# A change to a kernel

A Trainium2 kernel in raw Bass. Each change is traced through the code before it is run; then its result is given, and at the end why.

## The inputs

The reference program's inputs, by name, type and shape:

~~~text
x: float32 [12500, 256]
src: int32 [200000]
dst: int32 [200000]
L0_gnn_W: float32 [256, 512]
L0_gnn_b: float32 [256]
L0_ffn_router_w: float32 [8, 256]
L0_ffn_w1: float32 [8, 256, 256]
L0_ffn_b1: float32 [8, 256]
L0_ffn_w2: float32 [8, 256, 256]
L0_ffn_b2: float32 [8, 256]
~~~

## The kernel

This version passes the check below. Parts that the changes do not touch are left out, as marked.

~~~python
import concourse.bass as bass
from concourse import mybir
from concourse.alu_op_type import AluOpType as ALU
from contextlib import ExitStack
P = 128
N = 12500
D = 256
E = 8
EDGES = 200000
T = (N + P - 1) // P
TAIL = N - (T - 1) * P
NP = T * P
CH = 125
NCH = EDGES // CH
GC = 32
NG = NCH // GC
BITS = 7
EXP0 = 16
POW0 = 4 * 6
GA = 6
H1, H2 = 4, 25
TP = H1 * H2
assert TP >= T
KEY = 16384
B = 7
NB = T // B
XT = 256
RB = 14
R = 1 << RB
assert R >= NP + XT
NT = (2 * NP + E * (XT - 1)) // XT + 1
DUMMY = NT - 2 * NP // XT
ROWS = E * R + DUMMY * XT
SCALE = 64.0
EPS = 1e-5
class Count:
    def __init__(self, eng, sem):
        self.eng, self.sem, self.base, self.n = eng, sem, 0, 0
    def start(self, base):
        self.base, self.n = base, 0
    def done(self, instruction):
        instruction.then_inc(self.sem, 1)
        self.n += 1
    def settle(self):
        self.eng.wait_ge(self.sem, self.base + self.n)
def gnn_moe(nc, x, src_cols, edge_rows, wg, bg, rw, w1, b1, w2, b2, out):
    f32, f16, bf16, i32, u16, u8 = (mybir.dt.float32, mybir.dt.float16, mybir.dt.bfloat16, mybir.dt.int32, mybir.dt.uint16,
                               mybir.dt.uint8)
    ACT = mybir.ActivationFunctionType
    AX = mybir.AxisListType
    ds = bass.ds
    SIZE = {f32: 4, i32: 4, f16: 2, bf16: 2, u16: 2}
    agg_rows = nc.dram_tensor("agg_rows", [NP + P, D], f32).ap()
    tok_rows = nc.dram_tensor("tok_rows", [ROWS, 2 * D], f16).ap()
    y_rows = nc.dram_tensor("y_rows", [NT * XT, D], f32).ap()
    ctx = ExitStack()
    with ctx:
        def sb(name, shape, dt):
            return ctx.enter_context(nc.sbuf_tensor(name, shape, dt))
        def sem(name):
            return ctx.enter_context(nc.semaphore(name))
        xs = sb("xs", [P, T, D], f32)
        w1s = sb("w1s", [P, 2, E, 2, D], f16)
        w2s = sb("w2s", [P, 2, E, 2, D], f16)
        wgs = sb("wgs", [P, 2, 2, 2 * D], f16)
        rws = sb("rws", [P, 2, E], f32)
# ... lines 67 to 108 left out
            def __init__(self):
                self.at = 0
            def take(self, shape, dt):
                n = SIZE[dt]
                for s in shape[1:]:
                    n *= s
                a = arena[0:shape[0], self.at:self.at + n].bitcast(dt)
                self.at += (n + 31) // 32 * 32
                assert self.at <= arena_bytes, self.at
                names = "abcd"[:len(shape) - 1]
                if len(names) > 1:
                    a = a.rearrange(f"p ({' '.join(names)}) -> p {' '.join(names)}",
                                    **{k: s for k, s in zip(names, shape[1:])})
                return a
# ... lines 123 to 140 left out
        xl = one.take([P, 2, D], f16)
        pb = one.take([P, 2, D], f32)
        sf = one.take([P, 2, D], f32)
        wst = one.take([P, 2, D], f32)
        onesh = one.take([P, P], f16)
        brow = one.take([P, D], f16)
        bpart = xn[0:1, :, :].rearrange("p a d -> p (a d)").bitcast(f16)[:, 0:3 * D].rearrange("p (n d) -> p n d", d=D)
        brest = pb[0:1, 0, :]
        two = Arena()
        er = two.take([P, 2, B, 2 * CH], i32)
# ... lines 151 to 169 left out
        r7 = three.take([P, 8, B], f32)
        sidx = three.take([P, 2, 2, B], i32)
        pidx = three.take([P, 2, B], i32)
        four = Arena()
        xd = four.take([P, 2, 2, 2 * D], f16)
        xT = four.take([P, 2, 2, 2, XT], f16)
        h32 = four.take([P, 2, 2, XT], f32)
        hh = four.take([P, 2, 2, XT], f16)
        hl = four.take([P, 2, 2, XT], f16)
        yb = four.take([P, 2, 2, D], f32)
        four.at = (max(three.at, four.at) + 31) // 32 * 32
        tge = four.take([P, NT, E], f32)
        which = four.take([P, 2 * T], i32)
        whichf = four.take([P, 2 * T], f32)
        chosen = four.take([P, 2 * T, E], f32)
        b2s = four.take([P, E, D], f32)
        five = Arena()
        yg = five.take([P, 2, 2, B, D], f32)
        bank = [ctx.enter_context(nc.psum_tensor(f"bank{i}", [P, 512], f32)) for i in range(8)]
        s_src, s_small, s_wg = sem("s_src"), sem("s_small"), sem("s_wg")
        s_x = [sem(f"s_x{i}") for i in range(NB // 2)]
        s_wst = sem("s_wst")
        w_prep = sem("w_prep")
        zeroed, iota_ready, consts_ready = sem("zeroed"), sem("iota_ready"), sem("consts_ready")
        pool_done, vec_done = sem("pool_done"), sem("vec_done")
        passed, turn = sem("passed"), sem("turn")
        std_ready, ln_ready, var_ready = sem("std_ready"), sem("ln_ready"), sem("var_ready")
        onehots_ready, onehots_used, last_ready, last_taken = (sem("onehots_ready"), sem("onehots_used"),
                                                               sem("last_ready"), sem("last_taken"))
        xn_ready, xt_ready, xh_ready, xl_ready = sem("xn_ready"), sem("xt_ready"), sem("xh_ready"), sem("xl_ready")
        g_ready, self_added, agg_copied, self_copied = (sem("g_ready"), sem("self_added"), sem("agg_copied"),
                                                        sem("self_copied"))
        brow_zeroed, bparts_ready, s_brows, s_b2 = sem("brow_zeroed"), sem("bparts_ready"), sem("s_brows"), sem("s_b2")
        agg_stored = [sem("agg_stored0"), sem("agg_stored1")]
        s_brow = sem("s_brow")
        cid_ready, scaled, x32_ready = sem("cid_ready"), sem("scaled"), sem("x32_ready")
        er_full = [sem("er_full0"), sem("er_full1")]
        gat_ready = sem("gat_ready")
        consts3_ready = sem("consts3_ready")
        pidx_ready = sem("pidx_ready")
        pg_full = [sem("pg_full0"), sem("pg_full1")]
        pg_used = sem("pg_used")
        t_ready, tt_ready, ttc_ready, lg_ready = sem("t_ready"), sem("tt_ready"), sem("ttc_ready"), sem("lg_ready")
# ... lines 213 to 229 left out
        def tokens(a, t, n):
            return a[ds(t * P, n * P), :].rearrange("(s p) d -> p s d", p=P)
        @block.sync
        def _(sp):
            sp.dma_start(srcs, src_cols).then_inc(s_src, 16)
            sp.dma_start(bgs[:, :], bg.rearrange("(a d) -> a d", a=1).broadcast_to([P, D])).then_inc(s_small, 16)
            sp.dma_start(wgf, wg).then_inc(s_wg, 16)
            for c in range(len(s_x)):
                n = x_chunk if c < len(s_x) - 1 else x_chunk - 1
                sp.dma_start(xs[:, c * x_chunk:c * x_chunk + n, :], tokens(x, c * x_chunk, n)).then_inc(s_x[c], 16)
            sp.wait_ge(zeroed, 1)
            sp.dma_start(xs[0:TAIL, T - 1, :], x[(T - 1) * P:N, :]).then_inc(s_x[-1], 16)
            sp.dma_start(rws[:, :, :].rearrange("p a e -> p (a e)"), rw).then_inc(s_small, 16)
            sp.dma_start(b1s[:, :, :].rearrange("p a e -> p (a e)"), b1).then_inc(s_small, 16)
            sp.wait_ge(s_small, 48)
            sp.dma_start(agg_rows[NP:NP + P, :], bgs[:, :]).then_inc(s_brow, 16)
            sp.wait_ge(zt_ready, 1)
            for j in range(DUMMY):
                sp.dma_start(tok_rows[E * R + j * XT:E * R + (j + 1) * XT, :].rearrange("(h p) d -> p h d", p=P),
                             zt[:, :, :]).then_inc(dummies_stored, 16)
            sp.wait_ge(brow_zeroed, 1)
            sp.wait_ge(bparts_ready, 1)
            for n in range(3):
                sp.dma_start(brow[n:n + 1, :], bpart[:, n, :]).then_inc(s_brows, 16)
            def load_weight(w, e, u, k):
                if u >= 1:
                    sp.wait_ge(w_prep, u)
                sp.dma_start(wst, w[e, :, :].rearrange("(c k) f -> k c f", k=P)).then_inc(s_wst, 16)
            def store_agg(i):
                for k in range(2):
                    sp.wait_ge(agg_copied, 2 * i + k + 1)
                    sp.dma_start(agg_rows[ds((2 * i + k) * P, P), :], pb[:, k, :]).then_inc(agg_stored[k], 16)
            for u in range(2 * E):
                load_weight(w1 if u < E else w2, u % E, u, u % 2)
                store_agg(u)
            with sp.Fori(2 * E, T // 2) as i:
                store_agg(i)
            sp.wait_ge(zrow_ready, 1)
            sp.dma_start(b2s.rearrange("p a e -> p (a e)"),
                         b2.rearrange("e d -> (e d)").rearrange("(a n) -> a n", a=1).broadcast_to([P, E * D])
                         ).then_inc(s_b2, 16)
            sp.wait_ge(dummies_stored, 16 * DUMMY)
            for k in range(2):
                sp.wait_ge(scattered[k], 16 * 2 * B * (NB // 2))
            for e in range(E):
                row = sp.value_load(zrow[0:1, e:e + 1], min_val=0, max_val=E * R - XT)
                sp.dma_start(tok_rows[ds(row, XT), :].rearrange("(h p) d -> p h d", p=P),
                             zt[:, :, :]).then_inc(zeros_stored, 16)
            sp.wait_ge(zeros_stored, 16 * E)
            sp.wait_ge(tab_ready, 1)
            def load_tile(j, k):
                row = sp.value_load(tab[0:1, 1, ds(j, 1)], min_val=0, max_val=ROWS - XT)
                sp.dma_start(xd[:, k, :, :],
                             tok_rows[ds(row, XT), :].rearrange("(h p) d -> p h d", p=P)).then_inc(xd_full[k], 16)
            def store_tile(j, k):
                sp.wait_ge(y_taken, j + 1)
                sp.dma_start(y_rows[ds(j * XT, XT), :].rearrange("(h p) d -> p h d", p=P),
                             yb[:, k, :, :]).then_inc(y_stored[k], 16)
            for j in range(2):
                load_tile(j, j)
            for j in range(2):
                sp.wait_ge(xt4_ready, j + 1)
                load_tile(j + 2, j)
            with sp.Fori(0, NT // 2 - 2) as i:
                for k in range(2):
                    sp.wait_ge(xt4_ready, 2 * i + k + 3)
# ... lines 296 to 299 left out
            for k in range(2):
                sp.wait_ge(y_stored[k], 16 * (NT // 2))
            sp.sem_inc(experts_done, 1)
            with sp.Fori(0, NB - 1) as b:
                sp.wait_ge(out_ready, b + 1)
                sp.dma_start(tokens(out, b * B, B), xs[:, ds(b * B, B), :]).then_inc(s_out, 16)
# ... lines 306 to 310 left out
        def _(pool):
            did = Count(pool, pool_done)
            gp = nc.gpsimd
            gp.iota(iota, [[1, P], [0, 2]], 0, 0, allow_small_or_imprecise_dtypes=True).then_inc(iota_ready, 1)
            gp.memset(brow, 0.0).then_inc(brow_zeroed, 1)
            for j in range(GC):
                gp.memset(weigh[:, j // 2, :, j % 2], 2.0 ** (BITS * j + EXP0 - 127)).then_inc(iota_ready, 1)
            gp.memset(zt[:, :, :], 0.0).then_inc(zt_ready, 1)
            gp.memset(onesh, 1.0).then_inc(consts_ready, 1)
            did.done(gp.iota(pow2[:, :].bitcast(f32), [[1, NG]], POW0 // 4, 0, allow_small_or_imprecise_dtypes=True))
            gp.memset(xs[:, T - 1, :], 0.0).then_inc(zeroed, 1)
            gp.memset(one8[:, :], 1.0).then_inc(consts_ready, 1)
            gp.memset(zcol[:, :], 0.0).then_inc(consts_ready, 1)
            gp.memset(eps[:, :], EPS).then_inc(iota_ready, 1)
            gp.iota(nid[:, :], [[P, T]], 0, 1, allow_small_or_imprecise_dtypes=True).then_inc(consts_ready, 1)
            did.done(gp.memset(ident[:, :], 0.0))
            did.done(gp.memset(identh[:, :], 0.0))
            did.settle()
            gp.tensor_scalar(pow2[:, :], pow2[:, :].bitcast(f32), float(4 << 23), None, ALU.mult).then_inc(consts_ready, 1)
            for m in (ident, identh):
                gp.affine_select(out=m[:, :], in_=m[:, :], compare_op=ALU.not_equal, fill=1.0, base=0,
                                 pattern=[[-1, P]], channel_multiplier=1).then_inc(consts_ready, 1)
            def prepare_weight(ws, e, u, k):
                pool.wait_ge(s_wst, 16 * (u + 1))
                did.done(gp.tensor_scalar(wst, wst, SCALE, None, ALU.mult))
                did.settle()
                did.done(gp.tensor_copy(ws[:, 0, e, :, :], wst))
                did.settle()
                gp.tensor_tensor(ws[:, 1, e, :, :], wst, ws[:, 0, e, :, :], ALU.subtract).then_inc(w_prep, 1)
            def low_tokens(i, first):
                for k in range(2):
                    pool.wait_ge(x32_ready, 2 * i + k + 1)
                    if not first:
                        pool.wait_ge(g_ready, 2 * i + k - 1)
                    gp.tensor_tensor(xl[:, k, :], x32[:, k, :], xh[:, k, :], ALU.subtract).then_inc(xl_ready, 1)
            def add_self(i):
                for k in range(2):
                    pool.wait_ge(self_copied, 2 * i + k + 1)
                    xt_ = xs[:, ds(2 * i + k, 1), :].rearrange("p a d -> p (a d)")
                    gp.tensor_tensor(xt_, xt_, sf[:, k, :], ALU.add).then_inc(self_added, 1)
            gp.iota(kcode, [[KEY, CH]], KEY, 0, allow_small_or_imprecise_dtypes=True).then_inc(consts3_ready, 1)
            did.done(gp.memset(tri, 1.0))
            gp.memset(ones, 1.0).then_inc(consts3_ready, 1)
            gp.memset(msk, 0.0).then_inc(consts3_ready, 1)
            gp.memset(zero8, 0.0).then_inc(consts3_ready, 1)
            gp.iota(rank, [[-1, E]], E, 0, allow_small_or_imprecise_dtypes=True).then_inc(consts3_ready, 1)
            gp.iota(eoff, [[R, E]], 0, 0, allow_small_or_imprecise_dtypes=True).then_inc(consts3_ready, 1)
            did.settle()
            gp.affine_select(out=tri, in_=tri, compare_op=ALU.is_gt, fill=0.0, base=0,
                             pattern=[[1, P]], channel_multiplier=-1).then_inc(consts3_ready, 1)
            pool.wait_ge(s_small, 48)
            low_tokens(0, True)
            for u in range(2 * E):
                add_self(u)
                low_tokens(u + 1, False)
                prepare_weight(w1s if u < E else w2s, u % E, u, u % 2)
            with pool.Fori(2 * E, T // 2 - 1) as i:
                add_self(i)
                low_tokens(i + 1, False)
            add_self(T // 2 - 1)
            pool.wait_ge(cid_ready, 1)
            def gather_edges(b, k):
                pool.wait_ge(cid_ready, b + 2)
                pool.sem_inc(turn, 1)
                for s in range(B):
                    gp.indirect_dma_start(er[:, k, s, :], None, edge_rows,
                                          bass.IndirectOffsetOnAxis(cst[:, k, s:s + 1], 0)).then_inc(er_full[k], 16)
            with pool.Fori(0, NB // 2) as i:
                for k in range(2):
                    gather_edges(2 * i + k, k)
            pool.wait_ge(gat_ready, 1)
            for k in range(2):
                pool.wait_ge(agg_stored[k], 16 * (T // 2))
            pool.wait_ge(s_brow, 16)
            def gather_agg(b, k):
                pool.wait_ge(pidx_ready, b + 1)
                pool.sem_inc(turn, 1)
                for s in range(B):
                    gp.indirect_dma_start(pg[:, k, s, :], None, agg_rows,
                                          bass.IndirectOffsetOnAxis(pidx[:, k, s:s + 1], 0)).then_inc(pg_full[k], 16)
            def scatter_tokens(b, k):
                pool.wait_ge(sidx_ready, b + 1)
                pool.sem_inc(turn, 1)
                for s in range(B):
                    for r in range(2):
                        gp.indirect_dma_start(tok_rows, bass.IndirectOffsetOnAxis(sidx[:, k, r, s:s + 1], 0),
                                              thl[:, k, s, :], None).then_inc(scattered[k], 16)
            gather_agg(0, 0)
            with pool.Fori(0, NB // 2 - 1) as i:
                gather_agg(2 * i + 1, 1)
                scatter_tokens(2 * i, 0)
# ... lines 402 to 405 left out
            scatter_tokens(NB - 1, 1)
            pool.wait_ge(experts_done, 1)
            def gather_results(b, k):
                pool.wait_ge(yidx_ready, b + 1)
                pool.sem_inc(turn, 1)
                for s in range(B):
                    for r in range(2):
                        gp.indirect_dma_start(yg[:, k, r, s, :], None, y_rows,
                                              bass.IndirectOffsetOnAxis(yidx[:, k, r, s:s + 1], 0)
                                              ).then_inc(yg_full[k], 16)
            with pool.Fori(0, NB // 2) as i:
                for k in range(2):
                    gather_results(2 * i + k, k)
        @block.scalar
        def _(act):
            sc = nc.scalar
            act.wait_ge(var_ready, 1)
            act.wait_ge(iota_ready, 2 + GC)
            sc.activation(rstd[:, :], mv[:, :, 1], ACT.Sqrt, bias=eps[:, :]).then_inc(std_ready, 1)
            act.wait_ge(ln_ready, 1)
            act.wait_ge(s_brows, 48)
            def normalise(i):
                for k in range(2):
                    t = 2 * i + k
                    sc.activation(xn[:, k, :], xs[:, ds(t, 1), :].rearrange("p a d -> p (a d)"), ACT.Identity,
                                  bias=nmr[:, ds(t, 1)], scale=rstd[:, ds(t, 1)]).then_inc(xn_ready, 1)
            def take_transposed(i, first):
                for k in range(2):
                    act.wait_ge(xt_ready, 2 * i + k + 1)
                    sc.activation(xh[:, k, :], bank[k][:, 0:D], ACT.Copy).then_inc(xh_ready, 1)
                    if not first:
                        act.wait_ge(xl_ready, 2 * i + k - 1)
                    sc.activation(x32[:, k, :], bank[k][:, 0:D], ACT.Copy).then_inc(x32_ready, 1)
            def take_products(i, first):
                for k in range(2):
                    act.wait_ge(g_ready, 2 * i + k + 1)
                    if not first:
                        act.wait_ge(agg_stored[k], 16 * i)
                    sc.activation(pb[:, k, :], bank[5 + k][:, 0:D], ACT.Copy,
                                  scale=1.0 / SCALE).then_inc(agg_copied, 1)
                    if not first:
                        act.wait_ge(self_added, 2 * i + k - 1)
                    sc.activation(sf[:, k, :], bank[2 + k][:, 0:D], ACT.Copy,
                                  scale=1.0 / SCALE).then_inc(self_copied, 1)
            def scale_group(g):
                act.wait_ge(last_taken, g + 1)
                v = vbuf[:, ds(g, 1), :].rearrange("p a t -> p (a t)")
                sc.activation(v.bitcast(bf16), v, ACT.Copy, scale=pow2[:, ds(g, 1)].bitcast(f32)).then_inc(scaled, 1)
            def pair_step(i, first):
                normalise(i + 1)
                take_products(i, first)
                take_transposed(i + 1, False)
                scale_group(i)
            normalise(0)
            take_transposed(0, True)
            pair_step(0, True)
            with act.Fori(1, T // 2 - 1) as i:
                pair_step(i, False)
            take_products(T // 2 - 1, False)
            for g in range(T // 2 - 1, NG):
                scale_group(g)
            def token_batch(b, k):
                act.wait_ge(var_ready, b + 2)
                sc.activation(rstd[:, ds(b * B, B)], mv[:, ds(b * B, B), 1], ACT.Sqrt,
                              bias=eps[:, :]).then_inc(std_ready, 1)
                act.wait_ge(ln_ready, b + 2)
                for s in range(B):
                    t = b * B + s
                    sc.activation(t32[:, s, :], xs[:, ds(t, 1), :].rearrange("p a d -> p (a d)"), ACT.Identity,
                                  bias=nmr[:, ds(t, 1)], scale=rstd[:, ds(t, 1)]).then_inc(t_ready, 1)
                for s in range(B):
                    act.wait_ge(tt_ready, b * B + s + 1)
                    sc.activation(tT[:, s % 2, :], bank[s % 2][:, 0:D], ACT.Copy).then_inc(ttc_ready, 1)
                act.wait_ge(ldiff_ready, b + 1)
                sc.activation(lex, lg, ACT.Exp).then_inc(lexp_ready, 1)
            with act.Fori(0, NB // 2) as i:
                for k in range(2):
                    token_batch(2 * i + k, k)
            act.wait_ge(tab_ready, 1)
            def take_tokens(j, k, first):
                act.wait_ge(xt4_ready, j + 1)
                if not first:
                    act.wait_ge(h_ready, j - 1)
                sc.activation(xT[:, k, 0, :, :].rearrange("p a b -> p (a b)"),
                              bank[k][:, :].bitcast(f16)[:, 0:2 * XT], ACT.Copy).then_inc(xt4_hi, 1)
            def hidden(j, k, first):
                e = act.value_load(tab[0:1, 0, ds(j, 1)], min_val=0, max_val=E - 1)
                act.wait_ge(h_ready, j + 1)
                if not first:
                    act.wait_ge(hl_ready, j - 1)
                for c in range(2):
                    last = sc.activation(h32[:, k, c, :], bank[2 + k][:, c * XT:(c + 1) * XT], ACT.Gelu,
                                         bias=b1s[:, ds(e, 1), c], scale=1.0 / SCALE)
                last.then_inc(gelu_ready, 1)
            def step_of_two(i, first):
                for k in range(2):
                    take_tokens(2 * i + k + 2, k, False)
                    hidden(2 * i + k + 1, 1 - k, first and k == 0)
# ... lines 504 to 506 left out
            step_of_two(0, True)
            with act.Fori(1, NT // 2 - 1) as i:
                step_of_two(i, False)
            hidden(NT - 1, 1, False)
        @block.tensor
        def _(pe):
            mm = nc.tensor.matmul
            pe.wait_ge(consts_ready, 7)
            def group_of_chunks(g, k, first):
                pe.wait_ge(onehots_ready, g + 1)
                if not first:
                    pe.wait_ge(last_taken, g)
                for c in range(GC):
                    last = mm(bank[4][:, 0:TP], oh_lo[:, k, c // 2, :, c % 2], oh_hi[:, c // 2, :, c % 2],
                              start=(c == 0), stop=(c == GC - 1))
                last.then_inc(onehots_used, 1)
            def node_linear(i, k, first):
                pe.wait_ge(xh_ready, 2 * i + k + 1)
                pe.wait_ge(xl_ready, 2 * i + k + 1)
                if not first:
                    pe.wait_ge(self_copied, 2 * i + k - 1)
                    pe.wait_ge(agg_copied, 2 * i + k - 1)
                n = 0
                for c in range(2):
                    for a, w in ((xh, 0), (xh, 1), (xl, 0)):
                        for to, half in ((bank[2 + k], 0), (bank[5 + k], 1)):
                            mm(to[:, 0:D], a[:, k, c * P:(c + 1) * P], wgs[:, w, c, half * D:(half + 1) * D],
                               start=(n == 0), stop=(n == 5 and half == 0))
                        n += 1
                mm(bank[5 + k][:, 0:D], onesh, brow, start=False, stop=True).then_inc(g_ready, 1)
            def node_transposes(i, first):
                for k in range(2):
                    pe.wait_ge(xn_ready, 2 * i + k + 1)
                    if not first:
                        pe.wait_ge(x32_ready, 2 * i + k - 1)
                    for c in range(2):
                        last = nc.tensor.transpose(bank[k][:, c * P:(c + 1) * P], xn[:, k, c * P:(c + 1) * P],
                                                   ident[:, :])
                    last.then_inc(xt_ready, 1)
            def pair_step(i, first):
                node_transposes(i + 1, False)
                node_linear(i, 0, first)
                node_linear(i, 1, first)
# ... lines 550 to 552 left out
            node_transposes(0, True)
            pair_step(0, True)
            group_of_chunks(GA, 0, False)
            pair_step(1, False)
            group_of_chunks(GA + 1, 1, False)
            with pe.Fori(1, (NG - GA) // 2) as i:
                for u in range(2):
                    pair_step(2 * i + u, False)
                    group_of_chunks(2 * i + GA + u, u, False)
            with pe.Fori(NG - GA, T // 2 - 1) as i:
                pair_step(i, False)
            node_linear(T // 2 - 1, 0, False)
            node_linear(T // 2 - 1, 1, False)
            pe.wait_ge(consts3_ready, 7)
            def token_batch(b, k, first):
                for s in range(B + 1):
                    if s < B:
                        pe.wait_ge(t_ready, b * B + s + 1)
                        if not (first and s < 2):
                            pe.wait_ge(ttc_ready, b * B + s - 1)
                        for c in range(2):
                            last = nc.tensor.transpose(bank[s % 2][:, c * P:(c + 1) * P],
                                                       t32[:, s, c * P:(c + 1) * P], ident[:, :])
                        last.then_inc(tt_ready, 1)
                    if s >= 1:
                        q = s - 1
                        pe.wait_ge(ttc_ready, b * B + q + 1)
                        for c in range(2):
                            last = mm(bank[2][:, q * E:(q + 1) * E], tT[:, q % 2, c * P:(c + 1) * P], rws[:, c, :],
                                      start=(c == 0), stop=(c == 1))
                last.then_inc(lg_ready, 1)
                pe.wait_ge(msk_ready, b + 1)
                places = bank[3][:, 0:(B + 1) * E]
                mm(places, tri, msk.rearrange("p a e -> p (a e)"), start=True, stop=False)
                for s in range(B):
                    n = B - s
                    last = mm(bank[3][:, (s + 1) * E:(B + 1) * E].rearrange("p (a e) -> p a e", e=E), ones,
                              msk[:, s:s + 1, :].broadcast_to([P, n, E]), start=False, stop=(s == B - 1))
                last.then_inc(pos_ready, 1)
            token_batch(0, 0, True)
            token_batch(1, 1, False)
            with pe.Fori(1, NB // 2) as i:
                for k in range(2):
                    token_batch(2 * i + k, k, False)
            pe.wait_ge(tab_ready, 1)
            pe.wait_ge(w_prep, 2 * E)
            def tile_in(i, k, j, first):
                pe.wait_ge(xd_full[k], 16 * i + 16)
                if not first:
                    pe.wait_ge(xt4_hi, j - 1)
                    pe.wait_ge(xt4_lo, j - 1)
                for w in range(2):
                    flip = bank[k + 6 * w][:, :].bitcast(f16)
                    for c in range(2):
                        for h in range(2):
                            at = c * XT + h * P
                            last = nc.tensor.transpose(flip[:, at:at + P],
                                                       xd[:, k, h, w * D + c * P:w * D + (c + 1) * P], identh[:, :])
                last.then_inc(xt4_ready, 1)
            def expert_of(j):
                return pe.value_load(tab[0:1, 0, ds(j, 1)], min_val=0, max_val=E - 1)
            def tile_hidden(j, k, e, first):
                pe.wait_ge(xt4_hi, j + 1)
                pe.wait_ge(xt4_lo, j + 1)
                if not first:
                    pe.wait_ge(gelu_ready, j - 1)
                for f in range(2):
                    n = 0
                    for c in range(2):
                        for w, a in ((0, 0), (0, 1), (1, 0)):
                            last = mm(bank[2 + k][:, f * XT:(f + 1) * XT],
                                      w1s[:, w, ds(e, 1), c, f * P:(f + 1) * P].rearrange("p a f -> p (a f)"),
                                      xT[:, k, a, c, :], start=(n == 0), stop=(n == 5))
                            n += 1
                last.then_inc(h_ready, 1)
            def tile_out(j, k, e, first):
                pe.wait_ge(hh_ready, j + 1)
                pe.wait_ge(hl_ready, j + 1)
                if not first:
                    pe.wait_ge(y_taken, j - 1)
                n = 0
                for c in range(2):
                    for a, w in ((hh, 0), (hl, 0), (hh, 1)):
                        for h in range(2):
                            last = mm(bank[4 + k][:, h * D:(h + 1) * D], a[:, k, c, h * P:(h + 1) * P],
                                      w2s[:, w, ds(e, 1), c, :].rearrange("p a d -> p (a d)"),
                                      start=(n == 0 and h == 0), stop=(n == 5 and h == 1))
                        n += 1
                last.then_inc(y_ready, 1)
            def step_of_two(i, first):
                e = [expert_of(2 * i), expert_of(2 * i + 1), expert_of(2 * i + 2)]
                for k in range(2):
                    j = 2 * i + k
                    tile_in(i + 1, k, j + 2, False)
                    tile_hidden(j + 1, 1 - k, e[k + 1], first and k == 0)
                    tile_out(j, k, e[k], first)
# ... lines 649 to 651 left out
            step_of_two(0, True)
            with pe.Fori(1, NT // 2 - 1) as i:
                step_of_two(i, False)
            e = [expert_of(NT - 2), expert_of(NT - 1)]
# ... lines 656 to 659 left out
        def _(dve):
            ve = nc.vector
            did = Count(dve, vec_done)
            def step(instruction):
                did.done(instruction)
                did.settle()
            dve.wait_ge(s_src, 16)
            step(ve.tensor_scalar(part, srcs, P - 1, None, ALU.bitwise_and))
            step(ve.tensor_copy(lo7, part))
            step(ve.tensor_scalar(srcs, srcs, 7, None, ALU.logical_shift_right))
            step(ve.tensor_scalar(part, srcs, 41.0, None, ALU.mult))
            step(ve.tensor_scalar(part, part, 10, None, ALU.logical_shift_right))
            did.done(ve.tensor_copy(hi1, part))
            did.done(ve.scalar_tensor_tensor(hi2, part, -float(H2), srcs, ALU.mult, ALU.add))
            dve.wait_ge(s_small, 48)
            step(ve.tensor_scalar(brest, bgs[0:1, :], SCALE, None, ALU.mult))
            for n in range(3):
                step(ve.tensor_copy(bpart[:, n, :], brest))
                if n < 2:
                    step(ve.tensor_tensor(brest, brest, bpart[:, n, :], ALU.subtract))
            dve.sem_inc(bparts_ready, 1)
            dve.wait_ge(s_wg, 16)
            did.done(ve.tensor_scalar(wgf, wgf, SCALE, None, ALU.mult))
            did.settle()
            did.done(ve.tensor_copy(wgs[:, 0, :, :].rearrange("p a b -> p (a b)"), wgf))
            did.settle()
            did.done(ve.tensor_tensor(wgs[:, 1, :, :].rearrange("p a b -> p (a b)"), wgf,
                                      wgs[:, 0, :, :].rearrange("p a b -> p (a b)"), ALU.subtract))
            before = did.n
            def layer_statistics(b):
                for s in range(B):
                    did.done(ve.bn_stats(bst3[:, s, :], xs[:, ds(b * B + s, 1), :].rearrange("p a d -> p (a d)")))
                did.settle()
                dve.sem_inc(passed, 1)
                for s in range(B):
                    did.done(ve.bn_aggr(mvb[:, s, :], bst3[:, s, :]))
                did.settle()
                did.done(ve.tensor_copy(mv[:, ds(b * B, B), :], mvb[:, :, :]))
            dve.wait_ge(iota_ready, 2 + GC)
            dve.wait_ge(consts_ready, 7)
            def pairs(table, g):
                return table[:, ds(g * GC, GC)].rearrange("p (c q) -> p c q", q=2).unsqueeze(2)
            def low_onehots(g, k, first):
                if not first:
                    dve.wait_ge(onehots_used, g - 1)
                ve.tensor_tensor(oh_lo[:, k, :, :, :], iota[0:CH, :, :].unsqueeze(1).broadcast_to([CH, GC // 2, P, 2]),
                                 pairs(lo7, g).broadcast_to([CH, GC // 2, P, 2]), ALU.is_equal)
            def high_onehots(g, first):
                if not first:
                    dve.wait_ge(onehots_ready, g)
                did.done(ve.tensor_tensor(oh_1, iota[0:CH, 0:H1, :].unsqueeze(1).broadcast_to([CH, GC // 2, H1, 2]),
# ... lines 711 to 713 left out
                did.settle()
                did.done(ve.tensor_tensor(oh_1, oh_1, weigh, ALU.mult))
                did.settle()
                if not first:
                    dve.wait_ge(onehots_used, g)
                for a in range(H1):
                    last = ve.tensor_tensor(oh_hi[:, :, a * H2:(a + 1) * H2, :], oh_2,
                                            oh_1[:, :, a:a + 1, :].broadcast_to([CH, GC // 2, H2, 2]), ALU.mult)
                last.then_inc(onehots_ready, 1)
            def take_group(g):
                dve.wait_ge(onehots_used, g + 1)
                sums = bank[4][:, 0:T].bitcast(u16).rearrange("p (t h) -> p t h", h=2)
                ve.tensor_scalar(vbuf[:, ds(g, 1), :].rearrange("p a t -> p (a t)"), sums[:, :, 1], 7, None,
                                  ALU.logical_shift_right).then_inc(last_taken, 1)
            def group(g, k, first, base):
                did.start(base)
                low_onehots(g, k, isinstance(g, int) and g < 2)
                if not first:
                    take_group(g - 1)
                high_onehots(g, first)
            per = 2 * B + 1
            for c in range(len(s_x)):
                if c < GA:
                    group(c, c % 2, c == 0, before)
                    before += 3
                dve.wait_ge(s_x[c], 16 if c < len(s_x) - 1 else 32)
                for k in range(2):
                    did.start(before)
                    layer_statistics(2 * c + k)
                    before += per
            did.settle()
            dve.sem_inc(var_ready, 1)
            dve.wait_ge(std_ready, 1)
            did.done(ve.reciprocal(rstd[:, :], rstd[:, :]))
            did.settle()
            ve.scalar_tensor_tensor(nmr[:, :], mv[:, :, 0], -1.0, rstd[:, :], ALU.mult, ALU.mult).then_inc(ln_ready, 1)
            before += 1
            with dve.Fori(GA // 2, NG // 2) as i:
# ... lines 752 to 769 left out
            def give_chunks(b, k):
                ve.tensor_copy(cst[:, k, :], cid[:, ds(b * B, B)]).then_inc(cid_ready, 1)
            def edge_batch(b, k, i, ahead):
                dve.wait_ge(er_full[k], 16 * B * i + 16 * B)
                did.done(ve.tensor_tensor(ekey, er[:, k, :, CH:2 * CH],
# ... lines 775 to 803 left out
            def give_rows(b, k):
                did.done(ve.tensor_copy(pidx[:, k, :], gat[:, ds(b * B, B)]))
                did.settle()
                dve.sem_inc(pidx_ready, 1)
            def token_batch(b, k, i, first, ahead):
                def bc(a):
                    return a.unsqueeze(2).broadcast_to([P, B, E])
# ... lines 811 to 823 left out
                step(ve.reciprocal(rb, rb))
                ve.scalar_tensor_tensor(nb, mv[:, ds(b * B, B), 0], -1.0, rb, ALU.mult, ALU.mult).then_inc(ln_ready, 1)
                dve.wait_ge(t_ready, b * B + B)
                if not first:
# ... lines 828 to 844 left out
                def pick(top, hot):
                    step(ve.tensor_reduce(top, pr, AX.X, ALU.max))
                    step(ve.tensor_tensor(tmp, pr, bc(top), ALU.is_equal))
                    step(ve.tensor_tensor(tmp, tmp, rk, ALU.mult))
                    step(ve.tensor_reduce(q, tmp, AX.X, ALU.max))
                    step(ve.tensor_tensor(hot, rk, bc(q), ALU.is_equal))
# ... lines 851 to 922 left out
            def take_tokens(j, k, first):
                dve.wait_ge(xt4_ready, j + 1)
                if not first:
                    dve.wait_ge(h_ready, j - 1)
                ve.tensor_copy(xT[:, k, 1, :, :].rearrange("p a b -> p (a b)"),
                               bank[6 + k][:, :].bitcast(f16)[:, 0:2 * XT]).then_inc(xt4_lo, 1)
            def split_hidden(j, k, first):
                dve.wait_ge(gelu_ready, j + 1)
                if not first:
                    dve.wait_ge(y_ready, j - 1)
                ve.tensor_copy(hh[:, k, :, :], h32[:, k, :, :]).then_inc(hh_ready, 1)
                dve.wait_ge(hh_ready, j + 1)
                ve.tensor_tensor(hl[:, k, :, :], h32[:, k, :, :], hh[:, k, :, :], ALU.subtract).then_inc(hl_ready, 1)
            def take_results(i, j, k, first):
                e = dve.value_load(tab[0:1, 0, ds(j, 1)], min_val=0, max_val=E - 1)
                dve.wait_ge(y_ready, j + 1)
                if not first:
                    dve.wait_ge(y_stored[k], 16 * i)
                bias = b2s[:, ds(e, 1), :].broadcast_to([P, 2, D])
                ve.scalar_tensor_tensor(yb[:, k, :, :], bank[4 + k][:, :].rearrange("p (h d) -> p h d", h=2),
                                        1.0 / SCALE, bias, ALU.mult, ALU.add).then_inc(y_taken, 1)
            def step_of_two(i, first):
                for k in range(2):
                    j = 2 * i + k
                    take_tokens(j + 2, k, False)
                    split_hidden(j + 1, 1 - k, first and k == 0)
                    take_results(i, j, k, first)
# ... lines 950 to 958 left out
            take_results(NT // 2 - 1, NT - 1, 1, False)
            def give_slots(b, k, base):
                did.start(base)
                did.done(ve.tensor_copy(yidx[:, k, :, :], slots[:, :, ds(b * B, B)]))
                did.settle()
                dve.sem_inc(yidx_ready, 1)
            def result_batch(b, k, i, ahead, base):
                did.start(base)
                dve.wait_ge(yg_full[k], 16 * 2 * B * i + 16 * 2 * B)
# ... lines 968 to 985 left out
def kernel(x, src, dst, L0_gnn_W, L0_gnn_b, L0_ffn_router_w, L0_ffn_w1, L0_ffn_b1, L0_ffn_w2, L0_ffn_b2):
# ... lines 987 to 1006 left out
    args = [nc.dram_tensor(k, v.shape, mb.dt.from_np(v.dtype), kind="ExternalInput").ap() for k, v in arrays.items()]
    out = nc.dram_tensor("out", (N, D), mb.dt.float32, kind="ExternalOutput").ap()
# ... lines 1009 to 1011 left out
~~~

## The check

Each version is built for the chip and then run in the instruction-level simulator with its race detector on. The run must end, and the outputs must be finite and agree with the reference within bounds. A version can fail by a data race, a semaphore race, a deadlock, NaN or inf, wrong values, a read of memory that it has not written, or a refusal by the build. The simulator fills memory that was never written with NaN and refuses most reads of bytes that still belong to an earlier tile.

## Change 1, to the kernel above

~~~diff
--- before.py
+++ after.py
@@ -188,7 +188,7 @@
         bank = [ctx.enter_context(nc.psum_tensor(f"bank{i}", [P, 512], f32)) for i in range(8)]
         s_src, s_small, s_wg = sem("s_src"), sem("s_small"), sem("s_wg")
         s_x = [sem(f"s_x{i}") for i in range(NB // 2)]
-        s_wst = sem("s_wst")
+        s_wst = [sem("s_wst0"), sem("s_wst1")]
         w_prep = sem("w_prep")
         zeroed, iota_ready, consts_ready = sem("zeroed"), sem("iota_ready"), sem("consts_ready")
         pool_done, vec_done = sem("pool_done"), sem("vec_done")
@@ -251,18 +251,28 @@
             sp.wait_ge(bparts_ready, 1)
             for n in range(3):
                 sp.dma_start(brow[n:n + 1, :], bpart[:, n, :]).then_inc(s_brows, 16)
-            def load_weight(w, e, u, k):
-                if u >= 1:
-                    sp.wait_ge(w_prep, u)
-                sp.dma_start(wst, w[e, :, :].rearrange("(c k) f -> k c f", k=P)).then_inc(s_wst, 16)
+            def load_weight(w, e, c):
+                sp.dma_start(wst[:, c, :], w[ds(e, 1), c * P:(c + 1) * P, :].rearrange("e k f -> k (e f)")
+                             ).then_inc(s_wst[c], 16)
             def store_agg(i):
                 for k in range(2):
                     sp.wait_ge(agg_copied, 2 * i + k + 1)
                     sp.dma_start(agg_rows[ds((2 * i + k) * P, P), :], pb[:, k, :]).then_inc(agg_stored[k], 16)
-            for u in range(2 * E):
-                load_weight(w1 if u < E else w2, u % E, u, u % 2)
-                store_agg(u)
-            with sp.Fori(2 * E, T // 2) as i:
+            def store_and_load(i, c, w, e):
+                store_agg(i)
+                sp.wait_ge(w_prep, i + 1)
+                load_weight(w, e, c)
+            for c in range(2):
+                load_weight(w1, 0, c)
+            with sp.Fori(0, E - 1) as e:
+                for c in range(2):
+                    store_and_load(2 * e + c, c, w1, e + 1)
+            for c in range(2):
+                store_and_load(2 * E - 2 + c, c, w2, 0)
+            with sp.Fori(0, E - 1) as e:
+                for c in range(2):
+                    store_and_load(2 * E + 2 * e + c, c, w2, e + 1)
+            with sp.Fori(4 * E - 2, T // 2) as i:
                 store_agg(i)
             sp.wait_ge(zrow_ready, 1)
             sp.dma_start(b2s.rearrange("p a e -> p (a e)"),
@@ -330,13 +340,16 @@
             for m in (ident, identh):
                 gp.affine_select(out=m[:, :], in_=m[:, :], compare_op=ALU.not_equal, fill=1.0, base=0,
                                  pattern=[[-1, P]], channel_multiplier=1).then_inc(consts_ready, 1)
-            def prepare_weight(ws, e, u, k):
-                pool.wait_ge(s_wst, 16 * (u + 1))
-                did.done(gp.tensor_scalar(wst, wst, SCALE, None, ALU.mult))
-                did.settle()
-                did.done(gp.tensor_copy(ws[:, 0, e, :, :], wst))
-                did.settle()
-                gp.tensor_tensor(ws[:, 1, e, :, :], wst, ws[:, 0, e, :, :], ALU.subtract).then_inc(w_prep, 1)
+            def prepare_weight(ws, e, m, c, base):
+                did.start(base)
+                pool.wait_ge(s_wst[c], 16 * m + 16)
+                pool.sem_inc(turn, 1)
+                did.done(gp.tensor_scalar(wst[:, c, :], wst[:, c, :], SCALE, None, ALU.mult))
+                did.settle()
+                high, low = (ws[:, n, ds(e, 1), c, :].rearrange("p e f -> p (e f)") for n in range(2))
+                did.done(gp.tensor_copy(high, wst[:, c, :]))
+                did.settle()
+                gp.tensor_tensor(low, wst[:, c, :], high, ALU.subtract).then_inc(w_prep, 1)
             def low_tokens(i, first):
                 for k in range(2):
                     pool.wait_ge(x32_ready, 2 * i + k + 1)
@@ -360,11 +373,15 @@
                              pattern=[[1, P]], channel_multiplier=-1).then_inc(consts3_ready, 1)
             pool.wait_ge(s_small, 48)
             low_tokens(0, True)
-            for u in range(2 * E):
-                add_self(u)
-                low_tokens(u + 1, False)
-                prepare_weight(w1s if u < E else w2s, u % E, u, u % 2)
-            with pool.Fori(2 * E, T // 2 - 1) as i:
+            before_w = did.n
+            for n, ws in ((0, w1s), (2 * E, w2s)):
+                with pool.Fori(0, E) as e:
+                    for c in range(2):
+                        u = 2 * e + (n + c)
+                        add_self(u)
+                        low_tokens(u + 1, False)
+                        prepare_weight(ws, e, e + n // 2, c, before_w + 2 * u)
+            with pool.Fori(4 * E, T // 2 - 1) as i:
                 add_self(i)
                 low_tokens(i + 1, False)
             add_self(T // 2 - 1)
@@ -436,32 +453,35 @@
                     if not first:
                         act.wait_ge(xl_ready, 2 * i + k - 1)
                     sc.activation(x32[:, k, :], bank[k][:, 0:D], ACT.Copy).then_inc(x32_ready, 1)
-            def take_products(i, first):
-                for k in range(2):
-                    act.wait_ge(g_ready, 2 * i + k + 1)
-                    if not first:
-                        act.wait_ge(agg_stored[k], 16 * i)
-                    sc.activation(pb[:, k, :], bank[5 + k][:, 0:D], ACT.Copy,
-                                  scale=1.0 / SCALE).then_inc(agg_copied, 1)
-                    if not first:
-                        act.wait_ge(self_added, 2 * i + k - 1)
-                    sc.activation(sf[:, k, :], bank[2 + k][:, 0:D], ACT.Copy,
-                                  scale=1.0 / SCALE).then_inc(self_copied, 1)
+            def take_products(i, k, first):
+                act.wait_ge(g_ready, 2 * i + k + 1)
+                if not first:
+                    act.wait_ge(agg_stored[k], 16 * i)
+                sc.activation(pb[:, k, :], bank[5 + k][:, 0:D], ACT.Copy, scale=1.0 / SCALE).then_inc(agg_copied, 1)
+                if not first:
+                    act.wait_ge(self_added, 2 * i + k - 1)
+                sc.activation(sf[:, k, :], bank[2 + k][:, 0:D], ACT.Copy, scale=1.0 / SCALE).then_inc(self_copied, 1)
             def scale_group(g):
                 act.wait_ge(last_taken, g + 1)
                 v = vbuf[:, ds(g, 1), :].rearrange("p a t -> p (a t)")
                 sc.activation(v.bitcast(bf16), v, ACT.Copy, scale=pow2[:, ds(g, 1)].bitcast(f32)).then_inc(scaled, 1)
-            def pair_step(i, first):
-                normalise(i + 1)
-                take_products(i, first)
+            def pair_step(i, first, ahead):
+                take_products(i, 0, first)
+                if ahead:
+                    act.wait_ge(xt_ready, 2 * i + 4)
+                    normalise(i + 2)
+                take_products(i, 1, first)
                 take_transposed(i + 1, False)
                 scale_group(i)
             normalise(0)
             take_transposed(0, True)
-            pair_step(0, True)
-            with act.Fori(1, T // 2 - 1) as i:
-                pair_step(i, False)
-            take_products(T // 2 - 1, False)
+            normalise(1)
+            pair_step(0, True, True)
+            with act.Fori(1, T // 2 - 2) as i:
+                pair_step(i, False, True)
+            pair_step(T // 2 - 2, False, False)
+            take_products(T // 2 - 1, 0, False)
+            take_products(T // 2 - 1, 1, False)
             for g in range(T // 2 - 1, NG):
                 scale_group(g)
             def token_batch(b, k):
@@ -595,7 +615,7 @@
                 for k in range(2):
                     token_batch(2 * i + k, k, False)
             pe.wait_ge(tab_ready, 1)
-            pe.wait_ge(w_prep, 2 * E)
+            pe.wait_ge(w_prep, 4 * E)
             def tile_in(i, k, j, first):
                 pe.wait_ge(xd_full[k], 16 * i + 16)
                 if not first:
~~~

### Trace

1. The hunks in order:
 - `s_wst` becomes two semaphores.
 - On SP, `load_weight` loads one half `wst[:, c, :]`, and loops issue `store_and_load` (touching `w_prep`, `agg_stored`, `pb`).
 - On Pool, `prepare_weight` works on one half with register indices, a `did.start(base)` and a `turn` increment.
 - Pool's unrolled loop becomes two Foris of E trips, each with two halves.
 - On ACT, `take_products` is split by k. `normalise(i + 2)` moves between the halves behind `act.wait_ge(xt_ready, 2 * i + 4)`, and `pair_step` gets `ahead`.
 - On PE, the final wait is `w_prep >= 4 * E`.

2. Constants: T = 98, T // 2 = 49, E = 8, NG = 50, GA = 6, NB = 14.

3. SP load counts. Two loads come first (w1, e = 0, c = 0, 1). The first Fori has e = 0..6, so i = 0..13 and experts 1..7 of w1. Then i = 14, 15 load w2 expert 0. The second Fori gives i = 16..29 and w2 experts 1..7. That is 2 + 14 + 2 + 14 = 32 loads, 16 per half. `Fori(4 * E - 2, T // 2)` continues with i = 30..48, so `store_agg` covers 0..48 once each. The largest index is e + 1 = 7, inside w.

4. Pool counts. u = 2e + (n + c) runs 0..15 for w1s and 16..31 for w2s. m = e + n // 2 is 0..7, then 8..15. `pool.wait_ge(s_wst[c], 16 * m + 16)` therefore asks 16, 32, ..., 256, and load number m of half c is the one for that expert: m = 8 is w2 expert 0, issued by i = 14 + c. The rest loop 32..47 plus `add_self(48)` gives add_self 0..48 and low_tokens 0..48. PE's total of 32 equals the 32 `w_prep` increments.

5. Can a load overwrite a half still in use? The load for u + 2 is issued after `sp.wait_ge(w_prep, i + 1)` with i = u. `w_prep` is raised by the subtract, the last reader of `wst[:, c, :]` for u. At u = 0, load 2 waits for `w_prep >= 1`; at u = 13, load 15 waits for 14; at u = 29, load 31 waits for 30. Each half has at most one load in flight on its own semaphore, so the DMA page's hazard of two transfers filling one count does not arise: the next load on `s_wst[c]` is issued only after Pool saw the full 16 of the last.

6. The settle values. Before `before_w = did.n`, counted Pool instructions are the pow2 iota, the ident and identh memsets and tri: 4, with base still 0. Each `prepare_weight` counts two (scale and copy); the subtract goes to `w_prep`. base = 4 + 2u, so u = 0 waits 5 and 6, u = 16 waits 37 and 38, u = 31 waits 67 and 68. These equal the true cumulative counts, so in-place scale, copy and subtract are ordered. The Trainium skill's page on GPSIMD warns that consecutive Pool instructions are not a barrier; here both read-after-write edges have a wait.

7. `pool.sem_inc(turn, 1)` is new. No printed line waits on `turn`; printed Pool code already raises it after waits in `gather_edges` and `gather_agg`. DVE's left-out lines cannot be checked for a wait on it.

8. Operand shapes. `w[ds(e, 1), c * P:(c + 1) * P, :]` is [1, 128, 256], rearranged to [128, 256], matching `wst[:, c, :]`. Row k of half c is w row c·128 + k, the same mapping as the former `(c k) f -> k c f`. `ws[:, n, ds(e, 1), c, :]` is [P, 1, D], merged to [P, D] in the form PE's `tile_out` uses on w2s. All are SBUF operands and GpSimd touches no PSUM. The f16 and f32 dtypes are as before.

9. Does the longer life of wst, to u = 31 rather than 15, meet arena `two`, which may share its bytes? The Pool gathers into `er` start after `cid_ready`. The chunk ids come from the vote groups, and `scale_group(47)` sits after ACT's take_products(47), which waits `self_added` up to 2·47 = 94. That increment comes from Pool's add_self(46), issued after prepare u = 31. Pool's queue is FIFO, so the last wst read lies before those writes. DVE lines 752 to 769 are left out, so how `cid` waits on `scaled` is not visible.

10. ACT and xn. Can `normalise(i + 2)` overwrite xn before PE transposed pair i + 1? PE raises `xt_ready` twice per pair, so pair i + 1 finishes at 2(i + 2) = 2i + 4, exactly the new wait. At i = 0 the wait is 4; at i = 46 it is 96 and normalise(48) follows. The early `normalise(1)` stands after `take_transposed(0, True)`, which waited `xt_ready` 1 and 2, so xn of pair 0 is free. Pairs: 0, 1, then 2 at i = 0, then 3..48 for i = 1..46; step 47 has `ahead` False. All 49 appear once. The alias bpart in xn was read by SP before `s_brows` reached 48, waited earlier on ACT.

11. Is that wait circular? PE's pair_step(i) does node_transposes(i + 1) first, needing `xn_ready` up to 2i + 4 and `x32_ready` up to 2i + 2. Both come from ACT work before pair_step(i). So `xt_ready` 2i + 4 is reached before node_linear(i, 0) raises g_ready to 2i + 1, and the ACT wait is already met behind take_products(i, 0).

12. PSUM and the staging tiles. Products still leave in order k = 0, 1, so `agg_copied` and `self_copied` keep meaning 2i + k + 1. node_linear(i + 1, 0) needs 2i + 1, raised once ACT has read banks 5 and 2 for k = 0; PE then writes 2 and 5. Banks 0 and 1: transposes(i + 2) wait `x32_ready` 2i + 3 + k, raised by take_transposed(i + 1). xh is rewritten only after take_products(i, 1) saw g_ready 2i + 2, so PE's reads, and through `xl_ready` Pool's, are over; x32 keeps its `xl_ready` wait.

13. xs under the earlier normalise. normalise(i + 2) reads tiles 2i + 4 and 2i + 5; add_self(i + 2) writes them after `self_copied` 2i + 5 and more, raised by ACT later in program order. The read precedes the write.

14. Cross-engine cycle through weights. take_products(i) needs store_agg(i - 1); SP reaches that after `w_prep >= i - 1`, meaning prepare u = i - 2. That needs low_tokens(i - 1), whose x32 pair i - 1 came from ACT step i - 2, and load i - 2, issued behind store_agg(i - 4). All precede ACT step i. At i = 30 SP still waits `w_prep >= 29` only, and from SP's i = 30 on there is no weight wait. The chain descends, with no cycle.

15. Weighing: every changed count agrees with its producer. The riskiest new access is `normalise(i + 2)` into xn, closed by `act.wait_ge(xt_ready, 2 * i + 4)`; next is the reload of a wst half, closed by `sp.wait_ge(w_prep, i + 1)`. What remains is the unseen use of `turn` and the arena layout. The forecast is a pass.

Verdict before the run: it passes the check (chance of passing: 88 in 100).

### Result

The version passed the check.

## Why change 1 passed

A near version failed with a semaphore race:

~~~text
SemaphoreRace: Pool (I-679) waits for semaphore $110 s_wst >= 16, which can be met by SP (I-82) (incremented it to 16) and also by SP (I-83) (incremented it to 32): on hardware the wait may pass after either.
~~~

From that version to this one:

~~~diff
--- before.py
+++ after.py
@@ -189,5 +189,5 @@
         s_src, s_small, s_wg = sem("s_src"), sem("s_small"), sem("s_wg")
         s_x = [sem(f"s_x{i}") for i in range(NB // 2)]
-        s_wst = sem("s_wst")
+        s_wst = [sem("s_wst0"), sem("s_wst1")]
         w_prep = sem("w_prep")
         zeroed, iota_ready, consts_ready = sem("zeroed"), sem("iota_ready"), sem("consts_ready")
@@ -254,5 +254,5 @@
             def load_weight(w, e, c):
                 sp.dma_start(wst[:, c, :], w[ds(e, 1), c * P:(c + 1) * P, :].rearrange("e k f -> k (e f)")
-                             ).then_inc(s_wst, 16)
+                             ).then_inc(s_wst[c], 16)
             def store_agg(i):
                 for k in range(2):
@@ -341,7 +341,8 @@
                 gp.affine_select(out=m[:, :], in_=m[:, :], compare_op=ALU.not_equal, fill=1.0, base=0,
                                  pattern=[[-1, P]], channel_multiplier=1).then_inc(consts_ready, 1)
-            def prepare_weight(ws, e, u, c, base):
+            def prepare_weight(ws, e, m, c, base):
                 did.start(base)
-                pool.wait_ge(s_wst, 16 * u + 16)
+                pool.wait_ge(s_wst[c], 16 * m + 16)
+                pool.sem_inc(turn, 1)
                 did.done(gp.tensor_scalar(wst[:, c, :], wst[:, c, :], SCALE, None, ALU.mult))
                 did.settle()
@@ -380,5 +381,5 @@
                         add_self(u)
                         low_tokens(u + 1, False)
-                        prepare_weight(ws, e, u, c, before_w + 2 * u)
+                        prepare_weight(ws, e, e + n // 2, c, before_w + 2 * u)
             with pool.Fori(4 * E, T // 2 - 1) as i:
                 add_self(i)
~~~

The easiest place to break is the start of the weight loads. SP issues two at once: `for c in range(2): load_weight(w1, 0, c)`, with no wait between them. Pool must know that half 0 has landed before it scales `wst[:, 0, :]`.

In the near version both loads raise one `s_wst`. Its message says that Pool's wait for 16 can be met by SP I-82 or by SP I-83. The passing version has `.then_inc(s_wst[c], 16)` and `pool.wait_ge(s_wst[c], 16 * m + 16)`. Within a half, a reload waits `sp.wait_ge(w_prep, i + 1)`, raised by the subtract that last reads that half. Pool has by then seen the earlier full 16, so no two loads share a count while in flight.

The rule comes from the Trainium skill's DMA page, which asks for one semaphore per in-flight slot because early completions of a second DMA can fill the count; the message reports such a case.

The kernel before the change used one `s_wst` safely: each load after the first waited `sp.wait_ge(w_prep, u)`, so one was in flight. The near diff also adds `pool.sem_inc(turn, 1)`, which the message does not mention; its effect alone is not run.

On a chip. No chip run of this version is shown, and a pass in the simulator leaves that open.

The trace in hindsight. The forecast was right. Step 5 decided it: "Each half has at most one load in flight on its own semaphore" is the property the near version lacks across its two halves. Steps 3, 4 and 6 recount correctly: 32 loads, 16 per half, waits of 16 to 256, bases of 4 + 2u. The wait in step 10 runs from 4 to 96 as stated.

Step 7 left the use of `turn` open, and step 9 left DVE's lines and the arena overlap open, both on left-out lines. The pass settles them for the simulator in this version only.

To carry over. When a change splits a staging buffer so that two DMA loads are in flight at once, check that each in-flight half has its own completion semaphore, or that every wait on a shared one counts both loads, and that each half's next load waits for the last reader of that half.
